# A change to a kernel

A Trainium2 kernel in Tile. Each change is traced through the code before it is run; then its result is given, and at the end why.

## The kernel

This version passes the check below. Parts that the changes do not touch are left out, as marked.

~~~python
from contextlib import ExitStack
import concourse.bass as bass
import concourse.tile as tile
from concourse import mybir
from concourse.masks import make_identity
from concourse._compat import with_exitstack
FP = mybir.dt.float32
AF = mybir.ActivationFunctionType
ALU = mybir.AluOpType
AX = mybir.AxisListType
PSUM = bass.MemoryType.PSUM
P = 128
NEG = -1.0e30
def steps(*gens):
    for g in gens:
        yield from g
@with_exitstack
def hybrid_block_kernel(ctx: ExitStack, tc: tile.TileContext, ins: dict, out: bass.AP):
    nc = tc.nc
    x = ins["x"]
    B, C, HW = x.shape
    W = 64
    NC = C // P
    TB = 512
    NT = TB // P
    NBI = HW // TB
    NB = B * NBI
    E = ins["w1b"].shape[0]
    WIN = 64
    GRP = C // 32
    SCALE = float(C) ** -0.5
    EPS = 1e-5
    XBUFS = 3
    TBUFS = 4
    XW = TB + 2 * W
    AHEAD = NBI
    FETCH = 2
    I32, U32 = mybir.dt.int32, mybir.dt.uint32
    ENG = mybir.EngineType
    GROUPS = (*[2] * 13, *[1] * 6)
    assert sum(GROUPS) == NB
    first_of = [sum(GROUPS[:k]) for k in range(len(GROUPS))]
    where = [(k, j) for k, n in enumerate(GROUPS) for j in range(n)]
    U = 2
    UP = U * P
    slots_of = [2 * n * TB // UP for n in GROUPS]
    slots_of[0] -= E - 1
    slots_of[-1] += 2 * (E - 1)
    assert slots_of[0] > 0
    first_slot = [sum(slots_of[:k]) for k in range(len(GROUPS) + 1)]
    SLOTS = max(slots_of)
    N = B * HW
    ROOM = N + UP
    RW = C + 2 * E
    IN_RANGE = "a slot's expert and row are computed on the chip from counts of a known sum"
    const = ctx.enter_context(tc.tile_pool(name="const", bufs=1))
    xsp = ctx.enter_context(tc.tile_pool(name="xsp", bufs=3))
    xp = ctx.enter_context(tc.tile_pool(name="xp", bufs=XBUFS))
    xtp = ctx.enter_context(tc.tile_pool(name="xtp", bufs=TBUFS))
    vp = ctx.enter_context(tc.tile_pool(name="vp", bufs=3))
    w1p = ctx.enter_context(tc.tile_pool(name="w1p", bufs=1))
    w2p = ctx.enter_context(tc.tile_pool(name="w2p", bufs=2))
    w3p = ctx.enter_context(tc.tile_pool(name="w3p", bufs=3))
    w4p = ctx.enter_context(tc.tile_pool(name="w4p", bufs=4))
    rowp = ctx.enter_context(tc.tile_pool(name="rowp", bufs=7))
    w1sp = ctx.enter_context(tc.tile_pool(name="w1sp", bufs=3))
    hbm = ctx.enter_context(tc.tile_pool(name="hbm", bufs=1, space=bass.MemoryType.DRAM))
    ps_a = ctx.enter_context(tc.tile_pool(name="ps_a", bufs=5, space=PSUM))
    ps_s = ctx.enter_context(tc.tile_pool(name="ps_s", bufs=3, space=PSUM))
    xt, xT = {}, {}
    def load_x(g):
        if g >= NB:
            return
        b, i = divmod(g, NBI)
        t = xp.tile([P, NC, XW], FP, tag="x", name=f"x_{g}")
        lo, hi = max(0, i * TB - W), min(HW, i * TB + TB + W)
        at = lo - (i * TB - W)
        nc.sync.dma_start(
            t[:, :, at : at + hi - lo], x[b, :, lo:hi].rearrange("(c p) n -> p c n", p=P)
        )
        xt[g] = t
    def load_xT(g):
        if g >= NB:
            return
        b, i = divmod(g, NBI)
        t = xtp.tile([P, NT, C], FP, tag="xT", name=f"xT_{g}")
        nc.sync.dma_start(
            t, ins["xT"][b, i * TB : (i + 1) * TB, :].rearrange("(t p) c -> p t c", p=P)
        )
        xT[g] = t
    xs_of, stats = {}, {}
    def load_xs(g):
        if g >= NB:
            return
        b, i = divmod(g, NBI)
        pool, tag = (xtp, "xT") if g < NBI and g % 3 else (xsp, "xs")
        t = pool.tile([P, NC, TB], FP, tag=tag, name=f"xs_{g}")
        nc.sync.dma_start(
            t, x[b, :, i * TB : (i + 1) * TB].rearrange("(c p) n -> p c n", p=P)
        )
        xs_of[g] = t
    def channel_stats(g):
        if g >= NB:
            return
        b, i = divmod(g, NBI)
        t = xs_of.pop(g)
        if i == 0:
            stats[b] = w2p.tile([P, NC, NBI, 6], FP, tag="stats", name=f"stats_{b}")
        for c in range(NC):
            inst = nc.vector.bn_stats(stats[b][:, c, i, :], t[:, c, :])
            if b:
                tc.keep_in_program_order(inst)
# ... lines 113 to 117 left out
    def load_const(name, shape, src):
        t = const.tile(shape, FP, tag=name, name=name)
        nc.scalar.dma_start(t, src)
        return t
    def proj_w(*names):
        t = w2p.tile([P, len(names), NC, C], FP, tag="xc", name=names[0])
        for n, name in enumerate(names):
            nc.scalar.dma_start(t[:, n], ins[name].rearrange("(c p) o -> p c o", p=P))
        return (t[:, n] for n in range(len(names)))
# ... lines 127 to 129 left out
    outb = const.tile([P, C], FP, tag="outb", name="outb")
    nc.scalar.dma_start(outb, ins["bo"].partition_broadcast(P))
    A = ins["WpT"].shape[1]
    wpr = const.tile([P, NC, A + E], FP, tag="wpr", name="wpr")
# ... lines 134 to 138 left out
    w1b = const.tile([P, E, F1 + NC], FP, tag="w1b", name="w1b")
    w2 = const.tile([P, E, NC, C], FP, tag="w2", name="w2")
    b2b = const.tile([P, E, C], FP, tag="b2b", name="b2b")
    def load_experts():
        nc.sync.dma_start(w1b, ins["w1b"].rearrange("e p n -> p e n"))
        for e in range(E):
            nc.sync.dma_start(w2[:, e], ins["w2"][e].rearrange("(c p) f -> p c f", p=P))
        nc.sync.dma_start(b2b, ins["b2"].partition_broadcast(P))
    ident = const.tile([P, P], FP, tag="ident", name="ident")
    make_identity(nc, ident)
    nhalf = const.tile([P, 4], FP, tag="nhalf", name="nhalf")
    nc.gpsimd.memset(nhalf, -0.5)
    gavg = const.tile([P, P], FP, tag="gavg", name="gavg")
# ... lines 152 to 155 left out
        base=0, pattern=[[-GRP, P // GRP], [0, GRP]], channel_multiplier=1,
# ... lines 157 to 159 left out
        base=GRP - 1, pattern=[[GRP, P // GRP], [0, GRP]], channel_multiplier=-1,
    )
    NK = 4 * W
    mask = const.tile([P, NK], FP, tag="mask", name="mask")
    nc.gpsimd.memset(mask, NEG)
    pads = const.tile([P, 3], FP, tag="pads", name="pads")
# ... lines 166 to 182 left out
    for n in range(4):
        t = const.tile([P, NK + 3], FP, tag=f"logits_{n}", name=f"logits_{n}")
        nc.gpsimd.tensor_copy(t[:, NK:], pads)
        logits.append(t)
    band = const.tile([P, P], FP, tag="band", name="band")
# ... lines 188 to 190 left out
        base=0, pattern=[[1, P]], channel_multiplier=-1,
    )
    nc.gpsimd.affine_select(
        out=band, in_=band, compare_op=ALU.is_ge, fill=0.0,
        base=WIN - 1, pattern=[[-1, P]], channel_multiplier=1,
    )
    bandl = const.tile([P, WIN], FP, tag="bandl", name="bandl")
    nc.gpsimd.memset(bandl, 1.0)
    nc.gpsimd.affine_select(
        out=bandl[0:WIN], in_=bandl[0:WIN], compare_op=ALU.is_ge, fill=0.0,
        base=0, pattern=[[1, WIN]], channel_multiplier=-1,
    )
    nc.gpsimd.affine_select(
        out=bandl[WIN:P], in_=bandl[WIN:P], compare_op=ALU.is_ge, fill=0.0,
        base=-1, pattern=[[-1, WIN]], channel_multiplier=1,
    )
    before_ = const.tile([P, P], FP, tag="before", name="before")
    nc.gpsimd.memset(before_, 1.0)
    nc.gpsimd.affine_select(
        out=before_, in_=before_, compare_op=ALU.is_gt, fill=0.0,
        base=0, pattern=[[1, P]], channel_multiplier=-1,
    )
    ones = const.tile([P, P], FP, tag="ones", name="ones")
    nc.gpsimd.memset(ones, 1.0)
    def iota(name, shape, pattern, base=0, by_partition=0):
        t = const.tile(shape, FP, tag=name, name=name)
        nc.gpsimd.iota(
            t, pattern=pattern, base=base, channel_multiplier=by_partition,
            allow_small_or_imprecise_dtypes=True,
        )
        return t
    favour = iota("favour", [P, NT, E], [[0, NT], [-1, E]], base=E)
    region = iota("region", [P, E], [[ROOM, E]])
    place = iota("place", [P, NT], [[P, NT]], by_partition=1)
    upto = const.tile([1, E, E], FP, tag="upto", name="upto")
    nc.gpsimd.memset(upto, 1.0)
    nc.gpsimd.affine_select(
        out=upto, in_=upto, compare_op=ALU.is_ge, fill=0.0,
        base=0, pattern=[[1, E], [-1, E]], channel_multiplier=0,
    )
    slot_no = iota("slot_no", [1, SLOTS], [[1, SLOTS]])
    slot_row = iota("slot_row", [1, SLOTS], [[UP, SLOTS]])
    given = const.tile([1, E], FP, tag="given", name="given")
    nc.gpsimd.memset(given, 0.0)
    base = const.tile([1, E + 1], FP, tag="base", name="base")
    nc.gpsimd.memset(base, float(E * ROOM))
    blank = const.tile([P, U, RW], FP, tag="blank", name="blank")
    nc.gpsimd.memset(blank, 0.0)
    nc.vector.tensor_scalar_add(
        blank[:, :, C + E :].bitcast(U32), place[:, 0:U].unsqueeze(2).to_broadcast([P, U, E]),
        float(N),
    )
    rows_in = hbm.tile([E * ROOM + UP, RW], FP, tag="rows_in", name="rows_in")
    def rows_at(at):
        return rows_in[bass.ds(at, UP), :].rearrange("(t p) r -> p t r", p=P)
    nc.sync.dma_start(rows_at(E * ROOM), blank)
    stored = [
        nc.sync.dma_start(
            out[N:, :].rearrange("(t p) c -> p t c", p=P), blank[:, :, 0:C]
        ).ins
    ]
    def rsqrt(out_, var, eps, n, name):
        ve = w4p.tile([P, 4], FP, tag="ve", name=f"ve_{name}")
        nc.vector.tensor_scalar_add(ve[:, :n], var, eps)
        nc.gpsimd.tensor_tensor(out_, ve[:, :n], nhalf[:, :n], ALU.pow)
    def rsqrt_v(out_, var, eps, n, name):
        def four(tag, dtype=FP):
            return w4p.tile([P, 4], dtype, tag=tag, name=f"{tag}_{name}")[:, :n]
        ve, guess, t = four("nve"), four("guess", I32), four("nt")
        nc.vector.tensor_scalar_add(ve, var, eps)
        nc.vector.tensor_single_scalar(guess, ve.bitcast(I32), 1, op=ALU.arith_shift_right)
        nc.vector.tensor_scalar(guess, guess, -1.0, float(0x5F3759DF), ALU.mult, ALU.add)
        y = guess.bitcast(FP)
        for last in (False, False, True):
            nc.vector.tensor_mul(t, y, y)
            nc.vector.scalar_tensor_tensor(t, t, -0.5, ve, ALU.mult, ALU.mult)
            new = out_ if last else y
            nc.vector.scalar_tensor_tensor(new, t, 1.5, y, ALU.add, ALU.mult)
    qk = const.tile([P, NC, C], FP, tag="qk", name="qk")
    qb = const.tile([P, NC], FP, tag="qb", name="qb")
    vo = const.tile([P, NC, C + 1], FP, tag="vo", name="vo")
    qbk = const.tile([P, 1], FP, tag="qbk", name="qbk")
    bqb = w3p.tile([P, 2, NC, P], FP, tag="xl_tok", name="bqb")
    for ci in range(NC):
        nc.gpsimd.tensor_copy(bqb[:, 0, ci, :], bq[:, ci : ci + 1].to_broadcast([P, P]))
        nc.gpsimd.tensor_copy(bqb[:, 1, ci, :], bv[:, ci : ci + 1].to_broadcast([P, P]))
    def product(dst, pairs, n, name):
        ps = ps_a.tile([P, n], FP, tag="a", name=f"pw_{name}")
        for k, (lhsT, rhs) in enumerate(pairs):
            nc.tensor.matmul(ps, lhsT, rhs, start=(k == 0), stop=(k == NC - 1))
        return ps
    for c in range(NC):
        cols = slice(c * P, (c + 1) * P)
        both = range(NC)
# ... lines 285 to 296 left out
    mean_c = const.tile([P, P], FP, tag="mean_c", name="mean_c")
# ... lines 298 to 302 left out
    def image_norm(b):
        mv = w2p.tile([P, NC, 2], FP, tag="imv", name=f"imv_{b}")
        for c in range(NC):
            nc.vector.bn_aggr(mv[:, c, :], stats[b][:, c].rearrange("p i s -> p (i s)"))
        mean = w2p.tile([P, NC], FP, tag="imean", name=f"imean_{b}")
        nc.vector.tensor_copy(mean, mv[:, :, 0])
        gm = ps_a.tile([P, NC], FP, tag="a", name=f"gm_{b}")
        nc.tensor.matmul(gm, gavg, mean, start=True, stop=True)
        spread = w2p.tile([P, NC], FP, tag="ispread", name=f"ispread_{b}")
# ... lines 312 to 314 left out
        gv = ps_a.tile([P, NC], FP, tag="a", name=f"gv_{b}")
        nc.tensor.matmul(gv, gavg, spread, start=True, stop=True)
        vc = w2p.tile([P, NC], FP, tag="ivc", name=f"ivc_{b}")
        nc.vector.scalar_tensor_tensor(vc, gv, EPS, mv[:, :, 1], ALU.mult, ALU.add)
        rc = w2p.tile([P, NC], FP, tag="irc", name=f"irc_{b}")
# ... lines 320 to 322 left out
    def produce(g):
# ... lines 324 to 342 left out
        v = vp.tile([P, NT, C + 1], FP, tag="v", name=f"v_{g}")
        vt[g] = v
        if i == 0:
            v0[b] = w1p.tile([P, C + 1], FP, tag="v0", name=f"v0_{b}")
        for j in range(0 if i == 0 else 1, NT + 1):
            ps = ps_a.tile([P, C + 1], FP, tag="a", name=f"psv_{g}_{j}")
# ... lines 349 to 357 left out
        first = v0[b] if i == 0 else vt[g - 1][:, NT - 1, :]
        qdotb = w2p.tile([P, NT], FP, tag="qdotb", name=f"qdotb_{g}")
        ct[g] = qdotb
        H = P // 2
# ... lines 362 to 368 left out
        q = w2p.tile([P, NC, TB], FP, tag="q", name=f"q_{g}")
        qt[g] = q
        for co in range(NC):
            ps = ps_a.tile([P, TB], FP, tag="a", name=f"psq_{g}_{co}")
            for ci in range(NC):
                nc.tensor.matmul(
                    ps, qk[:, ci, co * P : (co + 1) * P], t[:, ci, W : W + TB],
                    start=(ci == 0), stop=(ci == NC - 1),
                )
            nc.scalar.activation(q[:, co, :], ps, AF.Identity, bias=qb[:, co : co + 1])
            if co == NC - 1:
                tc.keep_in_program_order(nc.vector.tensor_add(
                    xT[g], xT[g], outb.unsqueeze(1).to_broadcast([P, NT, C])
                ))
            yield
    def token_norm(srcs, name, rsqrt=rsqrt):
        mv = w2p.tile([P, NT, 2], FP, tag="tmv", name=f"tmv_{name}")
        for t, src in enumerate(srcs):
            st = w4p.tile([P, 6], FP, tag="tst", name=f"tst_{name}_{t}")
            nc.vector.bn_stats(st, src)
            nc.vector.bn_aggr(mv[:, t, :], st)
        rstd = w2p.tile([P, NT], FP, tag="trstd", name=f"trstd_{name}")
        rsqrt(rstd, mv[:, :, 1], 1e-5, NT, name)
        return mv, rstd
    wxs, sums, table, norm1 = {}, {}, {}, {}
    hots, chosens, tokens = {}, {}, {}
    dispatched = {k: [] for k in range(len(GROUPS))}
    latest = []
    def paced(inst):
        if latest:
            tc.add_manual_dep(
                inst.ins, latest[-1].name,
                mybir.DependencyInfo(mybir.DependencyClass.Sync, mybir.DependencyReason.DATA),
                reason="pace of the indirect transfers",
            )
        return inst
    def attend(g):
        if g >= NB:
            return
        b, i = divmod(g, NBI)
        t_, v, q, x1T = xn.pop(g), vt[g], qt.pop(g), xT[g]
        first = v0[b] if i == 0 else vt[g - 1][:, NT - 1, :]
        def softmax(pair):
            top = w4p.tile([P, 2], FP, tag="stop", name=f"stop_{g}_{pair}")
            rows = []
            for u in range(2):
                t = pair + u
                ps = ps_a.tile([P, NK], FP, tag="a", name=f"pss_{g}_{t}")
                for ci in range(NC):
                    nc.tensor.matmul(
                        ps, q[:, ci, t * P : (t + 1) * P], t_[:, ci, t * P : t * P + NK],
                        start=(ci == 0), stop=(ci == NC - 1),
# ... lines 421 to 430 left out
            pe = w2p.tile([P, 2, NK + 3], FP, tag="pe", name=f"pe_{g}_{pair}")
            den = w4p.tile([P, 2], FP, tag="den", name=f"den_{g}_{pair}")
# ... lines 433 to 439 left out
        def apply(pair, pe, den):
            pt = ps_a.tile([P, 2, 2, P], FP, tag="a", name=f"ptp_{g}_{pair}")
# ... lines 442 to 444 left out
            pT = w2p.tile([P, 2, 2, P], FP, tag="pT", name=f"pT_{g}_{pair}")
            latest.append(nc.scalar.copy(pT, pt).ins)
            yield
            ps = ps_a.tile([P, 2, C], FP, tag="a", name=f"psc_{g}_{pair}")
# ... lines 449 to 468 left out
        norm1[g] = token_norm([x1T[:, t, :] for t in range(NT)], f"a{g}")
    def tail(g):
# ... lines 471 to 474 left out
        xc = w2p.tile([P, NC, TB], FP, tag="xc", name=f"xc_{g}")
        for c in range(NC):
            pt = ps_a.tile([P, TB], FP, tag="a", name=f"ptx_{g}_{c}")
            for t in range(NT):
                nc.tensor.transpose(
                    pt[:, t * P : (t + 1) * P], x1T[:, t, c * P : (c + 1) * P], ident
                )
            nc.scalar.copy(xc[:, c, :], pt)
        yield
        mv, rstd = norm1.pop(g)
        pj = w2p.tile([P, NT, A], FP, tag="pj", name=f"pj_{g}")
        y8 = w2p.tile([P, NT, E], FP, tag="y8", name=f"y8_{g}")
        for pair in range(0, NT, 2):
            ps = ps_a.tile([P, 2, A + E], FP, tag="a", name=f"psp_{g}_{pair}")
            for u in range(2):
                t = pair + u
                for ci in range(NC):
                    nc.tensor.matmul(
                        ps[:, u, :], xc[:, ci, t * P : (t + 1) * P], wpr[:, ci, :],
                        start=(ci == 0), stop=(ci == NC - 1),
                    )
            for u in range(2):
                t = pair + u
                nc.vector.scalar_tensor_tensor(
                    pj[:, t, :], ps[:, u, 0:A], rstd[:, t : t + 1], bp, ALU.mult, ALU.add
                )
            nc.vector.tensor_copy(y8[:, pair : pair + 2, :], ps[:, :, A:])
            yield
        nc.scalar.activation(pj, pj, AF.Tanh)
        nc.vector.tensor_mul(pj, pj, wg.unsqueeze(1).to_broadcast([P, NT, A]))
        z = w2p.tile([P, NT], FP, tag="z", name=f"z_{g}")
        nc.vector.tensor_reduce(z, pj, AX.X, ALU.add)
        yield
        wx = w2p.tile([P, NT, C + 1 + E], FP, tag="wx", name=f"wx_{g}")
        wxs[g] = wx
        nc.scalar.activation(z, z, AF.Exp, scale=-1.0)
        nc.vector.tensor_scalar_add(z, z, 1.0)
        nc.vector.reciprocal(wx[:, :, C], z)
        gr = w2p.tile([P, NT], FP, tag="gr", name=f"gr_{g}")
        nc.vector.tensor_mul(gr, wx[:, :, C], rstd)
        for t in range(NT):
            nc.vector.tensor_scalar(
                wx[:, t, 0:C], x1T[:, t, :], mv[:, t, 0:1], gr[:, t : t + 1],
                ALU.subtract, ALU.mult,
            )
        nc.vector.tensor_mul(
            wx[:, :, C + 1 :], y8, gr.unsqueeze(2).to_broadcast([P, NT, E])
        )
        yield
        wl = w1p.tile([P, NT, C + 1 + E], FP, tag="wl", name=f"wl_{g}")
        if i == 0:
            nc.vector.memset(wl[WIN:P, 0, :], 0.0)
        else:
            nc.scalar.copy(wl[WIN:P, 0, :], wxs[g - 1][WIN:P, NT - 1, :])
        nc.scalar.copy(wl[WIN:P, 1:NT, :], wx[WIN:P, 0 : NT - 1, :])
        nc.scalar.copy(wl[0:WIN], wx[0:WIN])
        yield
        t2 = x1T
        lg = w2p.tile([P, NT, E], FP, tag="lg", name=f"lg_{g}")
        for t in range(NT):
            ps = ps_a.tile([P, C + 1 + E], FP, tag="a", name=f"psw_{g}_{t}")
            nc.tensor.matmul(ps[0:WIN], bandl, wl[:, t, :], start=True, stop=True)
            nc.tensor.matmul(ps[WIN:P], band[:, WIN:P], wx[:, t, :], start=True, stop=True)
            rden = w4p.tile([P, 1], FP, tag="rden", name=f"rden_{g}_{t}")
            nc.vector.reciprocal(rden, ps[:, C : C + 1])
            nc.vector.scalar_tensor_tensor(
                t2[:, t, :], ps[:, 0:C], rden, x1T[:, t, :], ALU.mult, ALU.add
            )
            nc.vector.scalar_tensor_tensor(
                lg[:, t, :], ps[:, C + 1 :], rden, y8[:, t, :], ALU.mult, ALU.add
            )
            if t == 1:
                yield
        mv, rstd = token_norm([t2[:, t, :] for t in range(NT)], f"f{g}", rsqrt_v)
        tok = w3p.tile([P, NT, RW], FP, tag="xl_tok", name=f"tok_{g}")
        for t in range(NT):
            nc.vector.tensor_scalar(
                tok[:, t, 0:C], t2[:, t, :], mv[:, t, 0:1], rstd[:, t : t + 1],
                ALU.subtract, ALU.mult,
            )
        scale = w2p.tile([P, 2, NT], FP, tag="scale", name=f"scale_{g}")
        nc.vector.tensor_scalar_add(scale[:, 0, :], rstd, 1.0)
        nc.vector.scalar_tensor_tensor(
            scale[:, 1, :], mv[:, :, 0], -1.0, rstd, ALU.mult, ALU.mult
        )
        for t in range(NT):
# ... lines 561 to 566 left out
        ).ins
        tc.declare_no_dep(inst, group="adds", reason="sums of other blocks' rows")
        tc.add_to_no_dep_group("stores", inst)
        stored.append(inst)
        load_xT(g + TBUFS)
        yield
        all_e = [P, NT, E]
        hot = hots[g] = w2p.tile([P, 2, NT, E], FP, tag="hot", name=f"hot_{g}")
        comb = w2p.tile([P, 2, NT], FP, tag="comb", name=f"comb_{g}")
        best = w2p.tile([P, 2, NT], FP, tag="best", name=f"best_{g}")
        for c in range(2):
            nc.vector.tensor_reduce(best[:, c, :], lg, AX.X, ALU.max)
            at = w2p.tile(all_e, FP, tag="at", name=f"at_{g}_{c}")
            nc.vector.tensor_tensor(
                at, lg, best[:, c, :].unsqueeze(2).to_broadcast(all_e), ALU.is_ge
            )
            nc.vector.tensor_mul(at, at, favour)
            first = w2p.tile([P, NT], FP, tag="first", name=f"first_{g}_{c}")
            nc.vector.tensor_reduce(first, at, AX.X, ALU.max)
            nc.vector.tensor_tensor(
                hot[:, c], at, first.unsqueeze(2).to_broadcast(all_e), ALU.is_equal
            )
            if c == 0:
                nc.vector.scalar_tensor_tensor(lg, hot[:, 0], NEG, lg, ALU.mult, ALU.add)
        diff = w2p.tile([P, NT], FP, tag="diff", name=f"diff_{g}")
        nc.vector.tensor_sub(diff, best[:, 0, :], best[:, 1, :])
        nc.vector.tensor_mul(diff, diff, rstd)
        nc.scalar.activation(diff, diff, AF.Tanh, scale=0.5)
        nc.vector.tensor_scalar(comb[:, 0, :], diff, 0.5, 0.5, ALU.mult, ALU.add)
        nc.vector.tensor_scalar(comb[:, 1, :], diff, -0.5, 0.5, ALU.mult, ALU.add)
        chosen = w2p.tile([P, NT, E], FP, tag="chosen", name=f"chosen_{g}")
        nc.vector.tensor_add(chosen, hot[:, 0], hot[:, 1])
        weight = w2p.tile([P, 2, NT, E], FP, tag="weight", name=f"weight_{g}")
        nc.vector.tensor_mul(
            weight, hot, comb.unsqueeze(3).to_broadcast([P, 2, NT, E])
        )
        nc.vector.tensor_add(tok[:, :, C : C + E], weight[:, 0], weight[:, 1])
        nc.vector.tensor_scalar_add(
            tok[:, :, C + E :].bitcast(U32), place.unsqueeze(2).to_broadcast([P, NT, E]),
            float(g * TB),
        )
        chosens[g] = chosen
        tokens[g] = tok
        yield
    def ranks(g):
        if not 0 <= g < NB:
            return
        k, j = where[g]
        n_blocks = GROUPS[k]
        hot = hots.pop(g)
        chosen, tok = chosens.pop(g), tokens.pop(g)
        yield
        yield
        psk = ps_a.tile([P, 2, NT, E], FP, tag="a", name=f"psk2_{g}")
        flat = chosen.rearrange("p t e -> p (t e)")
        nc.tensor.matmul(
            psk[:, 0].rearrange("p t e -> p (t e)"), before_, flat, start=True, stop=True
        )
        nc.tensor.matmul(
            psk[:, 1].rearrange("p t e -> p (t e)"), ones, flat, start=True, stop=True
        )
        so_far = w2p.tile([P, NT + 1, E], FP, tag="so_far", name=f"so_far_{g}")
        nc.vector.tensor_copy(so_far[:, 0, :], region if g == 0 else sums[g - 1][:, NT, :])
        for t in range(NT):
            nc.vector.tensor_add(so_far[:, t + 1, :], so_far[:, t, :], psk[:, 1, t, :])
        sums[g] = so_far
        row = w2p.tile([P, NT, E], FP, tag="row", name=f"row_{g}")
        nc.vector.tensor_add(row, psk[:, 0], so_far[:, 0:NT, :])
        own = w2p.tile([P, 2, NT, E], FP, tag="own", name=f"own_{g}")
        nc.vector.tensor_mul(own, hot, row.unsqueeze(1).to_broadcast([P, 2, NT, E]))
        rowf = w2p.tile([P, 2, NT], FP, tag="rowf", name=f"rowf_{g}")
        nc.vector.tensor_reduce(rowf, own, AX.X, ALU.add)
        rows = w3p.tile([P, 2, NT], U32, tag="rows", name=f"rows_{g}")
        nc.vector.tensor_copy(rows, rowf)
        yield
        def dispatch(inst):
            for i in range(k + 1):
                tc.declare_no_dep(
                    inst, group=f"dispatch_{i}", reason="no two tokens have one row"
                )
            tc.declare_no_dep(inst, group="fetch", reason="fetched rows are not written again")
            tc.add_to_no_dep_group(f"dispatch_{k}", inst)
            dispatched[k].append(inst)
            return inst
        def give(t, c):
            return nc.gpsimd.indirect_dma_start(
                out=rows_in[:, :],
                out_offset=bass.IndirectOffsetOnAxis(ap=rows[:, c, t : t + 1], axis=0),
                in_=tok[:, t, :], in_offset=None,
            )
        for t in range(NT):
            for c in range(2):
                if not first_of[3] <= g < NB - 2:
                    give_rows(0, k)
                    dispatch(paced(give(t, c)).ins)
                else:
                    waiting.append((k, lambda t=t, c=c: in_turn(
                        dispatch(give(t, c).ins), adds[-1:], given_rows
                    )))
            yield
        if j < n_blocks - 1:
            return
        n_slots, final = slots_of[k], g == NB - 1
        if final:
            pad = w2p.tile([1, E], I32, tag="pad", name=f"pad_{k}")
            nc.vector.tensor_copy(pad, so_far[0:1, NT, :])
            for e in range(E):
                at = nc.values_load(
                    pad[0:1, e : e + 1], engines=[ENG.SP], min_val=0, max_val=E * ROOM - UP,
                    skip_runtime_bounds_check_because=IN_RANGE,
                )
                dispatch(nc.sync.dma_start(rows_at(at), blank).ins)
            yield
        def small(name, shape=(1, E), dtype=FP):
            return w1p.tile(list(shape), dtype, tag=name, name=f"{name}_{k}")
        full = small("full", dtype=I32)
        nc.vector.scalar_tensor_tensor(
            full, so_far[0:1, NT, :], float(UP - 1) if final else 0.0, region[0:1],
            ALU.add, ALU.subtract,
        )
        nc.vector.tensor_single_scalar(full, full, UP.bit_length() - 1, op=ALU.arith_shift_right)
        slots, ends, end, start = small("slots"), small("ends", (1, E, E)), small("end"), small("start")
        nc.vector.tensor_copy(slots, full)
        nc.vector.tensor_sub(slots, slots, given)
        nc.vector.tensor_mul(ends, upto, slots.unsqueeze(1).to_broadcast([1, E, E]))
        nc.vector.tensor_reduce(end, ends, AX.X, ALU.add)
        nc.vector.tensor_sub(start, end, slots)
        step = small("step")
        nc.vector.tensor_sub(base[:, 0:E], given, start)
        nc.vector.scalar_tensor_tensor(
            base[:, 0:E], base[:, 0:E], float(UP), region[0:1], ALU.mult, ALU.add
        )
        nc.vector.tensor_sub(step, base[:, 1:], base[:, 0:E])
        yield
        nc.vector.tensor_scalar(start, start, -1.0, float(n_slots), ALU.mult, ALU.add)
        nc.vector.scalar_tensor_tensor(start, start, 0.0, slots, ALU.max, ALU.min)
        nc.vector.tensor_add(given, given, start)
        by_e = [1, n_slots, E]
        past = w1p.tile([1, SLOTS, E], FP, tag="past", name=f"past_{k}")[:, 0:n_slots]
        nc.vector.tensor_tensor(
            past, slot_no[:, 0:n_slots].unsqueeze(2).to_broadcast(by_e),
            end.unsqueeze(1).to_broadcast(by_e), ALU.is_ge,
        )
        which = small("which", (1, SLOTS))[:, 0:n_slots]
        nc.vector.tensor_reduce(which, past, AX.X, ALU.add)
        tab = table[k] = w3p.tile([1, 2, SLOTS], I32, tag="tab", name=f"tab_{k}")
        nc.vector.tensor_scalar_min(tab[:, 0, 0:n_slots], which, float(E - 1))
        yield
        nc.vector.tensor_mul(past, past, step.unsqueeze(1).to_broadcast(by_e))
        first_row = small("first_row", (1, SLOTS))[:, 0:n_slots]
        nc.vector.tensor_reduce(first_row, past, AX.X, ALU.add)
        nc.vector.scalar_tensor_tensor(
            first_row, first_row, base[:, 0:1], slot_row[:, 0:n_slots], ALU.add, ALU.add
        )
        nc.vector.tensor_scalar_min(tab[:, 1, 0:n_slots], first_row, float(E * ROOM))
        ready.append(k)
        yield
    ready = []
    adds = []
    waiting, given_rows = [], []
    def in_turn(inst, others, own):
        for d in others:
            tc.add_manual_dep(
                inst, d.name,
                mybir.DependencyInfo(
                    mybir.DependencyClass.NoSync, mybir.DependencyReason.SCHED_ONLY
                ),
                reason="order of the indirect transfers",
            )
        own.append(inst)
    def give_rows(n, k=None):
        while waiting and (n > 0 or k is not None and waiting[0][0] <= k):
            waiting.pop(0)[1]()
            n -= 1
    def experts():
        total = first_slot[-1]
        of = [(k, n) for k in range(len(GROUPS)) for n in range(slots_of[k])]
        def load(m, what, engines, most):
            k, n = of[m]
            return nc.values_load(
                table[k][0:1, what, n : n + 1], engines=list(engines), min_val=0,
                max_val=most, skip_runtime_bounds_check_because=IN_RANGE,
            )
        def expert_of(m, engines=(ENG.PE, ENG.DVE)):
            return load(m, 0, engines, E - 1)
        def fetch(m):
# ... lines 753 to 756 left out
            xs = rowp.tile([P, U, RW], FP, tag="xs", name=f"sx_{m}")
# ... lines 758 to 763 left out
            for d in dispatched[k]:
                tc.add_manual_dep(
# ... lines 766 to 770 left out
        def matrix(m):
            e = expert_of(m, [ENG.Activation])
            w1s = w1sp.tile([P, F1 + NC], FP, tag="w1s", name=f"w1s_{m}")
            nc.scalar.copy(w1s, w1b[:, e, :])
            return w1s
        def pixels(m, xs):
            pt = ps_s.tile([P, NC, UP], FP, tag="s", name=f"ptx_{m}")
            for c in range(NC):
                for t in range(U):
                    nc.tensor.transpose(
                        pt[:, c, t * P : (t + 1) * P], xs[:, t, c * P : (c + 1) * P], ident
                    )
            xc = w2p.tile([P, NC, UP], FP, tag="sxc", name=f"xc_{m}")
            nc.scalar.copy(xc, pt)
            return xc
        def hidden(m, w1s, xc):
            ps = ps_s.tile([P, NC, UP], FP, tag="s", name=f"psh_{m}")
            for f in range(NC):
                for ci in range(NC):
                    o = ci * C + f * P
                    nc.tensor.matmul(
                        ps[:, f, :], w1s[:, o : o + P], xc[:, ci, :],
                        start=(ci == 0), stop=(ci == NC - 1),
                    )
            h = w2p.tile([P, NC, UP], FP, tag="sh", name=f"h_{m}")
            for f in range(NC):
                inst = nc.scalar.activation(
                    h[:, f, :], ps[:, f, :], AF.Gelu, bias=w1s[:, F1 + f : F1 + f + 1]
                )
            latest.append(inst.ins)
            return h
        def output(m, e, h, xs):
            ps = ps_s.tile([P, U, C], FP, tag="s", name=f"psy_{m}")
            ys = xs[:, :, 0:C]
            done[m] = xs
            for t in range(U):
                for f in range(NC):
                    nc.tensor.matmul(
                        ps[:, t, :], h[:, f, t * P : (t + 1) * P], w2[:, e, f, :],
                        start=(f == 0), stop=(f == NC - 1),
                    )
                nc.vector.tensor_add(ys[:, t, :], ps[:, t, :], b2b[:, e, :])
                nc.vector.tensor_scalar_mul(
                    ys[:, t, :], ys[:, t, :], xs[:, t, bass.ds(e + C, 1)]
                )
                yield
        def add(m, xs):
            k, n = of[m]
            behind = adds[-U:]
            if n == 0:
                at = 1 + sum(GROUPS[:k])
                behind = behind + stored[0 if k == 0 else at : at + GROUPS[k]]
            for t in range(U):
                inst = nc.gpsimd.indirect_dma_start(
                    out=out, out_offset=bass.IndirectOffsetOnAxis(
                        ap=xs[:, t, C + E : C + E + 1].bitcast(U32), axis=0
                    ),
                    in_=xs[:, t, 0:C], in_offset=None, compute_op=ALU.add,
                ).ins
                tc.declare_no_dep(
                    inst, group="stores", keep=behind, reason="rows of a later group's blocks"
                )
                tc.declare_no_dep(
                    inst, group="adds", keep=behind, reason="behind the slot before, no other"
                )
                for d in behind:
                    tc.add_manual_dep(
                        inst, d.name,
                        mybir.DependencyInfo(
                            mybir.DependencyClass.Sync, mybir.DependencyReason.DATA
                        ),
                        reason="sums of one row",
                    )
                tc.add_to_no_dep_group("adds", inst)
                in_turn(inst, given_rows[-2:], [])
                adds.append(inst)
            give_rows(2)
        raw = {m: fetch(m) for m in range(FETCH)}
# ... lines 849 to 866 left out
    STEPS, LAG = {NB: 14, NB + 1: 8}, 0.35
    begins = [at + 2 + LAG for at in first_of[1:]] + [NB + 2.0]
    knots = [(at, max(0, n - FETCH - 1)) for at, n in zip(begins, first_slot)]
    stream, done = experts(), 0
    def follow(at):
        nonlocal done
        due = 0
        for (a, m), (b, n) in zip(knots, knots[1:]):
            if at >= a:
                due = m + (n - m) * min(1.0, (at - a) / (b - a))
        while done < 2 * U * due:
            done += 1
            next(stream, None)
# ... lines 880 to 897 left out
def kernel(**inputs):
# ... lines 899 to 901 left out
    def chunks(v):
        return np.moveaxis(v.reshape(*v.shape[:-1], -1, P), -1, 0)
    x = np.asarray(inputs["x"])
    B, C, H, W = x.shape
# ... lines 906 to 928 left out
    }
    nc = bacc.Bacc("TRN2", target_bir_lowering=False, num_devices=1)
    arrays, aps = {}, {}
    for name, a in laid.items():
        a = np.ascontiguousarray(a)
        arrays[f"in_{name}"] = a
        aps[name] = nc.dram_tensor(f"in_{name}", a.shape, FP, kind="ExternalInput").ap()
    out = nc.dram_tensor("out", (B * H * W + 2 * P, C), FP, kind="ExternalOutput").ap()
    with tile.TileContext(nc) as tc:
        hybrid_block_kernel(tc, aps, out)
    r = run_bass_kernel_spmd(nc, [arrays], core_ids=[0])
    return np.moveaxis(r.results[0]["out"][: B * H * W].reshape(B, H, W, C), -1, 1)
~~~

## The check

Each version is built for the chip and then run in the instruction-level simulator with its race detector on. The run must end, and the outputs must be finite and agree with the reference within bounds. A version can fail by a data race, a semaphore race, a deadlock, NaN or inf, wrong values, a read of memory that it has not written, or a refusal by the build. The simulator fills memory that was never written with NaN and refuses most reads of bytes that still belong to an earlier tile. Tile gives a tile its slot at its first write; tiles of one tag take their slots in the order in which the code first writes them, while other ready work may be reordered; a deadlock over slots is found when the kernel is built. The race detector takes semaphore waits and drains, with what follows from them, as order. Queue order serves between TensorE's matmuls and transposes, except in the row-tile case below; on another engine it does not order a compute instruction's write after an earlier compute instruction's read, whatever the distance. It also counts as data races, when nothing orders them, two engines on one PSUM bank and 32-partition quadrant, reads included; two matmuls from different row tiles of one tiling mode into one bank and quadrant; and two Pool instructions in which different Q7 cores both read or both write the same 16 partitions, the cores being counted from each operand's start partition. A wait on an engine's compute instruction covers its earlier compute instructions. Most reads of SBUF or PSUM bytes last written under another tensor's name are refused, padding included.

## Change 1, to the kernel above

~~~diff
--- before.py
+++ after.py
@@ -37,20 +37,22 @@
     FETCH = 2
     I32, U32 = mybir.dt.int32, mybir.dt.uint32
     ENG = mybir.EngineType
-    GROUPS = (*[2] * 13, *[1] * 6)
+    GROUPS = (3, *[2] * 11, *[1] * 7)
     assert sum(GROUPS) == NB
     first_of = [sum(GROUPS[:k]) for k in range(len(GROUPS))]
     where = [(k, j) for k, n in enumerate(GROUPS) for j in range(n)]
     U = 2
     UP = U * P
     slots_of = [2 * n * TB // UP for n in GROUPS]
-    slots_of[0] -= E - 1
-    slots_of[-1] += 2 * (E - 1)
+    slots_of[0] -= E
+    slots_of[-1] += 2 * E
     assert slots_of[0] > 0
     first_slot = [sum(slots_of[:k]) for k in range(len(GROUPS) + 1)]
     SLOTS = max(slots_of)
     N = B * HW
-    ROOM = N + UP
+    PAD = P + E
+    ROOM = N // 2 + 2 * P
+    HALF = E * ROOM + P
     RW = C + 2 * E
     IN_RANGE = "a slot's expert and row are computed on the chip from counts of a known sum"
     const = ctx.enter_context(tc.tile_pool(name="const", bufs=1))
@@ -220,7 +222,12 @@
         )
         return t
     favour = iota("favour", [P, NT, E], [[0, NT], [-1, E]], base=E)
-    region = iota("region", [P, E], [[ROOM, E]])
+    region = const.tile([P, U, E], FP, tag="region", name="region")
+    for k in range(U):
+        nc.gpsimd.iota(
+            region[:, k, :], pattern=[[ROOM, E]], base=k * HALF, channel_multiplier=0,
+            allow_small_or_imprecise_dtypes=True,
+        )
     place = iota("place", [P, NT], [[P, NT]], by_partition=1)
     upto = const.tile([1, E, E], FP, tag="upto", name="upto")
     nc.gpsimd.memset(upto, 1.0)
@@ -229,7 +236,7 @@
         base=0, pattern=[[1, E], [-1, E]], channel_multiplier=0,
     )
     slot_no = iota("slot_no", [1, SLOTS], [[1, SLOTS]])
-    slot_row = iota("slot_row", [1, SLOTS], [[UP, SLOTS]])
+    slot_row = iota("slot_row", [1, SLOTS], [[P, SLOTS]])
     given = const.tile([1, E], FP, tag="given", name="given")
     nc.gpsimd.memset(given, 0.0)
     base = const.tile([1, E + 1], FP, tag="base", name="base")
@@ -240,9 +247,9 @@
         blank[:, :, C + E :].bitcast(U32), place[:, 0:U].unsqueeze(2).to_broadcast([P, U, E]),
         float(N),
     )
-    rows_in = hbm.tile([E * ROOM + UP, RW], FP, tag="rows_in", name="rows_in")
+    rows_in = hbm.tile([U * HALF, RW], FP, tag="rows_in", name="rows_in")
     def rows_at(at):
-        return rows_in[bass.ds(at, UP), :].rearrange("(t p) r -> p t r", p=P)
+        return rows_in.rearrange("(t n) r -> n t r", t=U)[bass.ds(at, P)]
     nc.sync.dma_start(rows_at(E * ROOM), blank)
     stored = [
         nc.sync.dma_start(
@@ -390,8 +397,12 @@
         rstd = w2p.tile([P, NT], FP, tag="trstd", name=f"trstd_{name}")
         rsqrt(rstd, mv[:, :, 1], 1e-5, NT, name)
         return mv, rstd
-    wxs, sums, table, norm1 = {}, {}, {}, {}
-    hots, chosens, tokens = {}, {}, {}
+    wl = const.tile([P, NT + 1, C + 1 + E], FP, tag="wl", name="wl")
+    sums, table, norm1 = {}, {}, {}
+    hots, chosens, tokens, pairs_of = {}, {}, {}, {}
+    PAIRS = E * (E - 1) // 2
+    earlier = const.tile([P, PAIRS], FP, tag="earlier", name="earlier")
+    nc.vector.memset(earlier, 0.0)
     dispatched = {k: [] for k in range(len(GROUPS))}
     latest = []
     def paced(inst):
@@ -505,8 +516,7 @@
         z = w2p.tile([P, NT], FP, tag="z", name=f"z_{g}")
         nc.vector.tensor_reduce(z, pj, AX.X, ALU.add)
         yield
-        wx = w2p.tile([P, NT, C + 1 + E], FP, tag="wx", name=f"wx_{g}")
-        wxs[g] = wx
+        wx = w1p.tile([P, NT, C + 1 + E], FP, tag="wx", name=f"wx_{g}")
         nc.scalar.activation(z, z, AF.Exp, scale=-1.0)
         nc.vector.tensor_scalar_add(z, z, 1.0)
         nc.vector.reciprocal(wx[:, :, C], z)
@@ -521,13 +531,12 @@
             wx[:, :, C + 1 :], y8, gr.unsqueeze(2).to_broadcast([P, NT, E])
         )
         yield
-        wl = w1p.tile([P, NT, C + 1 + E], FP, tag="wl", name=f"wl_{g}")
         if i == 0:
             nc.vector.memset(wl[WIN:P, 0, :], 0.0)
         else:
-            nc.scalar.copy(wl[WIN:P, 0, :], wxs[g - 1][WIN:P, NT - 1, :])
-        nc.scalar.copy(wl[WIN:P, 1:NT, :], wx[WIN:P, 0 : NT - 1, :])
-        nc.scalar.copy(wl[0:WIN], wx[0:WIN])
+            nc.scalar.copy(wl[WIN:P, 0, :], wl[WIN:P, NT, :])
+        nc.scalar.copy(wl[WIN:P, 1:, :], wx[WIN:P])
+        nc.scalar.copy(wl[0:WIN, 0:NT, :], wx[0:WIN])
         yield
         t2 = x1T
         lg = w2p.tile([P, NT, E], FP, tag="lg", name=f"lg_{g}")
@@ -594,8 +603,24 @@
         nc.scalar.activation(diff, diff, AF.Tanh, scale=0.5)
         nc.vector.tensor_scalar(comb[:, 0, :], diff, 0.5, 0.5, ALU.mult, ALU.add)
         nc.vector.tensor_scalar(comb[:, 1, :], diff, -0.5, 0.5, ALU.mult, ALU.add)
-        chosen = w2p.tile([P, NT, E], FP, tag="chosen", name=f"chosen_{g}")
-        nc.vector.tensor_add(chosen, hot[:, 0], hot[:, 1])
+        chosen = w2p.tile([P, NT, 2, E], FP, tag="chosen", name=f"chosen_{g}")
+        nc.vector.tensor_add(
+            chosen, *(hot[:, c].unsqueeze(2).to_broadcast([P, NT, 2, E]) for c in range(2))
+        )
+        both = w2p.tile([P, NT, PAIRS], FP, tag="both", name=f"both_{g}")
+        H, D = E // 2, E // 2 - 1
+        at = chosen[:, :, 0, :]
+        ahead = bass.AP(at.tensor, at.offset + 1, [*at.ap[0:2], [1, D], [1, E]])
+        nc.vector.tensor_mul(
+            both[:, :, 0 : D * E].rearrange("p t (d e) -> p t d e", e=E),
+            at.unsqueeze(2).to_broadcast([P, NT, D, E]), ahead,
+        )
+        nc.vector.tensor_mul(both[:, :, D * E :], at[:, :, 0:H], at[:, :, H:])
+        upto_t = w2p.tile([P, NT + 1, PAIRS], FP, tag="upto_t", name=f"upto_t_{g}")
+        nc.vector.memset(upto_t[:, 0, :], 0.0)
+        for t in range(NT):
+            nc.vector.tensor_add(upto_t[:, t + 1, :], upto_t[:, t, :], both[:, t, :])
+        pairs_of[g] = both, upto_t
         weight = w2p.tile([P, 2, NT, E], FP, tag="weight", name=f"weight_{g}")
         nc.vector.tensor_mul(
             weight, hot, comb.unsqueeze(3).to_broadcast([P, 2, NT, E])
@@ -616,24 +641,51 @@
         hot = hots.pop(g)
         chosen, tok = chosens.pop(g), tokens.pop(g)
         yield
-        yield
-        psk = ps_a.tile([P, 2, NT, E], FP, tag="a", name=f"psk2_{g}")
-        flat = chosen.rearrange("p t e -> p (t e)")
-        nc.tensor.matmul(
-            psk[:, 0].rearrange("p t e -> p (t e)"), before_, flat, start=True, stop=True
-        )
-        nc.tensor.matmul(
-            psk[:, 1].rearrange("p t e -> p (t e)"), ones, flat, start=True, stop=True
-        )
-        so_far = w2p.tile([P, NT + 1, E], FP, tag="so_far", name=f"so_far_{g}")
-        nc.vector.tensor_copy(so_far[:, 0, :], region if g == 0 else sums[g - 1][:, NT, :])
+        both, upto_t = pairs_of.pop(g)
+        psr = ps_a.tile([P, PAIRS], FP, tag="a", name=f"psk0_{g}")
+        nc.tensor.matmul(psr, ones, earlier, start=True, stop=False)
+        nc.tensor.matmul(psr, before_, upto_t[:, NT, :], start=False, stop=True)
+        yield
+        nc.vector.tensor_add(earlier, earlier, upto_t[:, NT, :])
+        seen = w1p.tile([P, NT, PAIRS], FP, tag="seen", name=f"seen_{g}")
+        nc.vector.tensor_add(
+            seen, upto_t[:, 0:NT, :], psr.unsqueeze(1).to_broadcast([P, NT, PAIRS])
+        )
+        nc.vector.tensor_mul(seen, seen, both)
+        odd = w2p.tile([P, NT], FP, tag="odd", name=f"odd_{g}")
+        nc.vector.tensor_reduce(odd, seen, AX.X, ALU.add)
+        odd_i = w2p.tile([P, NT], I32, tag="odd_i", name=f"odd_i_{g}")
+        nc.vector.tensor_copy(odd_i, odd)
+        nc.vector.tensor_single_scalar(odd_i, odd_i, 1, op=ALU.bitwise_and)
+        nc.vector.tensor_copy(odd, odd_i)
+        by_colour = w2p.tile([P, NT, U, E], FP, tag="by_colour", name=f"by_colour_{g}")
+        nc.vector.tensor_mul(
+            by_colour[:, :, 1, :], chosen[:, :, 0, :], odd.unsqueeze(2).to_broadcast([P, NT, E])
+        )
+        nc.vector.tensor_sub(by_colour[:, :, 0, :], chosen[:, :, 0, :], by_colour[:, :, 1, :])
+        yield
+        psk = ps_a.tile([P, 2, NT, U * E], FP, tag="a", name=f"psk2_{g}")
+        flat = by_colour.rearrange("p t k e -> p (t k e)")
+        for n, lhsT in enumerate((before_, ones)):
+            nc.tensor.matmul(
+                psk[:, n].rearrange("p t e -> p (t e)"), lhsT, flat, start=True, stop=True
+            )
+        so_far = w2p.tile([P, NT + 1, U * E], FP, tag="so_far", name=f"so_far_{g}")
+        nc.vector.tensor_copy(
+            so_far[:, 0, :],
+            sums[g - 1][:, NT, :] if g else region.rearrange("p k e -> p (k e)"),
+        )
         for t in range(NT):
             nc.vector.tensor_add(so_far[:, t + 1, :], so_far[:, t, :], psk[:, 1, t, :])
         sums[g] = so_far
-        row = w2p.tile([P, NT, E], FP, tag="row", name=f"row_{g}")
+        row = w2p.tile([P, NT, U * E], FP, tag="row", name=f"row_{g}")
         nc.vector.tensor_add(row, psk[:, 0], so_far[:, 0:NT, :])
+        nc.vector.tensor_mul(row, row, by_colour.rearrange("p t k e -> p t (k e)"))
+        nc.vector.tensor_add(row[:, :, 0:E], row[:, :, 0:E], row[:, :, E:])
         own = w2p.tile([P, 2, NT, E], FP, tag="own", name=f"own_{g}")
-        nc.vector.tensor_mul(own, hot, row.unsqueeze(1).to_broadcast([P, 2, NT, E]))
+        nc.vector.tensor_mul(
+            own, hot, row[:, :, 0:E].unsqueeze(1).to_broadcast([P, 2, NT, E])
+        )
         rowf = w2p.tile([P, 2, NT], FP, tag="rowf", name=f"rowf_{g}")
         nc.vector.tensor_reduce(rowf, own, AX.X, ALU.add)
         rows = w3p.tile([P, 2, NT], U32, tag="rows", name=f"rows_{g}")
@@ -668,23 +720,31 @@
             return
         n_slots, final = slots_of[k], g == NB - 1
         if final:
-            pad = w2p.tile([1, E], I32, tag="pad", name=f"pad_{k}")
+            pad = w2p.tile([1, U * E], I32, tag="pad", name=f"pad_{k}")
             nc.vector.tensor_copy(pad, so_far[0:1, NT, :])
-            for e in range(E):
+            H = PAD // U
+            for e in range(U * E):
                 at = nc.values_load(
-                    pad[0:1, e : e + 1], engines=[ENG.SP], min_val=0, max_val=E * ROOM - UP,
+                    pad[0:1, e : e + 1], engines=[ENG.SP], min_val=0, max_val=U * HALF - PAD,
                     skip_runtime_bounds_check_because=IN_RANGE,
                 )
-                dispatch(nc.sync.dma_start(rows_at(at), blank).ins)
+                dispatch(nc.sync.dma_start(
+                    rows_in[bass.ds(at, PAD), :].rearrange("(t p) r -> p t r", p=H), blank[0:H]
+                ).ins)
             yield
         def small(name, shape=(1, E), dtype=FP):
             return w1p.tile(list(shape), dtype, tag=name, name=f"{name}_{k}")
+        count = small("count", (1, U, E))
+        nc.vector.scalar_tensor_tensor(
+            count.rearrange("p k e -> p (k e)"), so_far[0:1, NT, :],
+            float(P - 1) if final else 0.0, region[0:1].rearrange("p k e -> p (k e)"),
+            ALU.add, ALU.subtract,
+        )
         full = small("full", dtype=I32)
-        nc.vector.scalar_tensor_tensor(
-            full, so_far[0:1, NT, :], float(UP - 1) if final else 0.0, region[0:1],
-            ALU.add, ALU.subtract,
-        )
-        nc.vector.tensor_single_scalar(full, full, UP.bit_length() - 1, op=ALU.arith_shift_right)
+        nc.vector.tensor_tensor(
+            full, count[:, 0], count[:, 1], ALU.max if final else ALU.min
+        )
+        nc.vector.tensor_single_scalar(full, full, P.bit_length() - 1, op=ALU.arith_shift_right)
         slots, ends, end, start = small("slots"), small("ends", (1, E, E)), small("end"), small("start")
         nc.vector.tensor_copy(slots, full)
         nc.vector.tensor_sub(slots, slots, given)
@@ -694,7 +754,7 @@
         step = small("step")
         nc.vector.tensor_sub(base[:, 0:E], given, start)
         nc.vector.scalar_tensor_tensor(
-            base[:, 0:E], base[:, 0:E], float(UP), region[0:1], ALU.mult, ALU.add
+            base[:, 0:E], base[:, 0:E], float(P), region[0:1, 0], ALU.mult, ALU.add
         )
         nc.vector.tensor_sub(step, base[:, 1:], base[:, 0:E])
         yield
@@ -816,11 +876,10 @@
                 yield
         def add(m, xs):
             k, n = of[m]
-            behind = adds[-U:]
-            if n == 0:
-                at = 1 + sum(GROUPS[:k])
-                behind = behind + stored[0 if k == 0 else at : at + GROUPS[k]]
+            at = 1 + sum(GROUPS[:k])
+            first = stored[0 if k == 0 else at : at + GROUPS[k]] if n == 0 else []
             for t in range(U):
+                behind = adds[-U:][:1] + first
                 inst = nc.gpsimd.indirect_dma_start(
                     out=out, out_offset=bass.IndirectOffsetOnAxis(
                         ap=xs[:, t, C + E : C + E + 1].bitcast(U32), axis=0
~~~

### Trace

1. The hunks in order.
- `GROUPS` becomes (3, 2×11, 1×7); `slots_of[0] -= E`, `slots_of[-1] += 2 * E`; new `PAD`, `HALF`; `ROOM = N // 2 + 2 * P`.
- `region` becomes [P, U, E], two Pool iotas.
- `slot_row` steps by P.
- `rows_in` has U·HALF rows; `rows_at` takes P rows from each half.
- Persistent const tiles `wl` [P, NT+1, C+1+E] and `earlier` [P, PAIRS].
- `wx` moves from w2p to w1p; `wxs` goes.
- The carry reads `wl[WIN:P, NT, :]`.
- `chosen` doubled; new `both`, `upto_t`, hand-built AP `ahead`.
- `ranks`: new `psr` (ps_a, tag "a"), `seen`, `odd`, `odd_i`, `by_colour`; `psk`, `so_far`, `row` widen to U·E.
- Final padding: U·E DMAs of PAD rows; `count`, `full` by min or max.
- `base` scales by P.
- `add`: `behind` is formed per t.

2. Numbers. 3+22+7 = 32 = NB, equal to the old 26+6; N = 32·512 = 16384. NT = 4, C = 256, NC = 2. E is not printed; the name `y8` suggests 8, and the old assert `8 - (E-1) > 0` gives E ≤ 8. With E = 8: slots_of[0] = 12−8 = 4, pairs 8, singles 4, last 4+16 = 20 = SLOTS. Total 128+8 = 136. ROOM = 8448, HALF = 67712, PAD = 136, PAIRS = 28. Row numbers stay below 135424, exact in fp32.

3. `wl`. At g = 0 `memset(wl[WIN:P, 0, :], 0.0)`, then slices 1..4 of the upper partitions from `wx[WIN:P]`, and slices 0..3 of the lower. The matmul reads `wl[:, t, :]`, t < 4, all written. For i > 0 slice 4 of the upper half holds the previous block's last tile, written under the same name, and the copy reads it before the overwrite. The Trainium skill, "VectorE: DVE Perf Modes", warns that the DRAIN does not make a same-engine read-after-write safe; here the read and the overwrite overlap on one tile, so Tile tracks the WAR and emits the wait. `wx` has no reader left beyond its own `tail`, so one buffer serves.

4. `ahead`. Does it leave `chosen`? `at.ap` is [partition, [2E, NT], [1, E]]; the element read is 1+d+e, at most 1+2+7 = 10 < 16, inside the doubled row. Columns 0..23 cover circular distances 1..3, columns 24..27 distance 4 (`at[:, :, 0:H]` times `at[:, :, H:]`). That is 28 pairs, each once, so every token has one 1 in `both`. Later dims step along the partition only. All operands are SBUF from partition 0.

5. `psr`. `start=True` with `ones, earlier`, then `start=False` with `before_`, same 28 columns, own tile and bank. `earlier` is zeroed by the memset before g = 0. The add to `earlier` after the yield follows the matmul's read through a tracked WAR. Could holding `psr` across a yield exhaust tag "a"? `tail` steps between allocate and release their tiles, with five slots; `psr` is read in the next step and released. The interleaving lines 880 to 897 are left out. `psk` is 2·4·16·4 = 512 bytes; two single-matmul groups on disjoint columns, as the Trainium skill, "PSUM — Partial Sum Buffer", allows, since `first_mm` clears bits and not data. Each VectorE op has one PSUM input at most.

6. Colours. `seen` = tokens of the same pair in earlier blocks + earlier partitions + earlier t of the partition: a running rank per pair, so colours alternate within each pair. An expert belongs to 7 pairs, each with colour 0 ahead by 0 or 1: 0 ≤ c0 − c1 ≤ 7. Then c0 ≤ (16384+7)/2 < 8196, and 8196+136 < ROOM. `bitwise_and` on I32 stands beside an `arith_shift_right` of the same form; the Trainium skill, "DVE: scalar operands, raw-bit mode, write accounting and state across instructions", gives AND as exact in bit mode. `row` times `by_colour`, folded, leaves the row of the token's colour for each chosen expert; both choices share a colour. The fold writes columns 0:8 from 0:8 and 8:16, a two-source op with exact in-place overlap.

7. Slot supply. Non-final: full = floor(min/128). After T tokens, Σ min ≥ (2T − 28·2)/2 = T − 28 (c0 − c1 sums to at most 56). Σ floor ≥ (T − 28 − 8·127)/128 = T/128 − 8.16. The cumulative budget is T/128 − 8, so a shortfall of one slot is possible in an extreme case. Such a slot has `past` all ones, row = `base[E]` + slot_row, clamped by `min` to E·ROOM, the blank rows. `rows_at(E * ROOM)` covers 67584..67711 in both halves, exactly the end of HALF. Final: Σ ceil(max/128) ≤ (16384+28+1016)/128 = 136.16, so ≤ 136; the final group offers given-complement 20, total 136, with one short only if an extreme shortfall and an extreme need coincide. Random inputs sit far from that.

8. Padding. Final slots read up to ceil(max/128)·128 in both halves. For the smaller colour the gap is at most 7+127 = 134 ≤ PAD = 136, so every fetched row is written. H = 68; `blank[0:68]` is [68, 2, RW], matching the view; its index column holds N + place, 16384..16384+128+67, inside `out`. `at` maximum: 2·HALF − 136 exceeds any `so_far`. Do the 16 blank DMAs race? They pass through `dispatch`, as the 8 did, and their rows are disjoint: each starts past its own region's tokens and ends before the next.

9. `fetch` is partly left out; its source view is not printed. The diff does not touch it, and `rows_at` keeps the shape [P, U, RW] of `xs`.

10. `add`. Slot m, t = 0: adds ends [.., (m−1,0), (m−1,1)]; `adds[-2:][:1]` = (m−1,0). At t = 1: [.., (m−1,1), (m,0)] gives (m−1,1). At m = 0, t = 0 it is empty; at m = 0, t = 1, adds = [(0,0)], `adds[-2:][:1]` = (0,0), an extra harmless wait. Two chains result, one per colour. Token rows of different chains are disjoint, since both copies of a token share a colour. Do blank rows collide across chains? The full `blank` has t = 0 rows N+0..127 and t = 1 rows N+128..255, disjoint. The padding differs: `(t p)` with p = 68 writes row at+j with index N+j for j < 68 and N+128+(j−68) for j ≥ 68, the same in both halves.

11. Following that. Final slot of expert e: colour 0 region fetches padding j = 0.. with indices N+0.., added by (m,0). Colour 1 region fetches padding j = 0.. with the same N+0.., added by (m,1). `declare_no_dep(inst, group="adds", keep=behind)` removes the edge between them, and `behind` of (m,1) is (m−1,1) only. `in_turn(inst, given_rows[-2:], [])` is NoSync. Both are accumulating DMAs into row N of `out` with nothing between. Unless a count is a multiple of 128, both halves have padding; with 8 experts this is close to certain. Even a pure blank slot's t = 0 rows N.. meet colour 1 padding j < 68. Could a transitive wait order them? Both read `xs` and issue back to back; the wait on (m−1,1) lies between, and it does not cover (m,0). The rows are discarded, so values are unharmed, but the accesses overlap unordered.

12. Weighing. Space grows by about 2 KiB (`wl` +1 KiB, `wx` −4 KiB, new small tiles), with no total to form. Steps 3 to 9 close. Step 11 stands: unordered accumulates on the rows from N in the last group. The forecast is a data race there, provided the detector follows the actual indices; a pass is the alternative.

Verdict before the run: it fails with a data race (chance of passing: 27 in 100).

### Result

The version failed with a data race.

~~~text
RaceCondition: Single-core race (core 0)
READ(out) without proper synchronization with prior op WRITE(out) that updates DMASW0_49 to 992, but this READ only waited on DMASW0_49 >= 976. Both are SDMA packets (numbered per (queue, engine) ring, over the whole run, in the order their producers registered them): prior is packet #488 on SWDGE queue 0 (qPoolDynamic) engine 8; current is packet #489 on SWDGE queue 0 (qPoolDynamic) engine 8: same ring (engine 8), but no packet from #488 up to (not including) #489 carries DMB, and a bit on the later packet itself orders nothing before it. Remedy: DMB on the earlier packet (or one between them [cut]
Prior Instruction I-17078 :  PL DMACopy wait:S[DVE_49]>=5047 out=[dt.float32@out_set:[[256, 16640], [1, 256]]] in=[dt.float32@sx_116_16830_set:[[544, 128], [1, 256]], dt.uint32@sx_116_16830_set+264:[[544, 128], [1, 1]], R[Pool_last_index_17076]] queue=qPoolDynamic mode=Copy oob_is_err=True cce_op=AluOpType.add single_packet=False ant_dge_precooked=False  update:S[DMASW0_49]+=16
Current Instruction I-17081 :  PL DMACopy wait:S[DVE_49]>=5049 out=[dt.float32@out_set:[[256, 16640], [1, 256]]] in=[dt.float32@sx_116_16830_set+272:[[544, 128], [1, 256]], dt.uint32@sx_116_16830_set+536:[[544, 128], [1, 1]], R[Pool_last_index_17079]] queue=qPoolDynamic mode=Copy oob_is_err=True cce_op=AluOpType.add single_packet=False ant_dge_precooked=False  update:S[DMASW1_49]+=16
~~~

## Trying a fix

Step 11 found this. Slot 116 = 136 - 20 opens the last group; I-17078 adds its t = 0 half, I-17081, at `sx_116` + 272, its t = 1 half. Both halves' padding likely carries indices from N. Each colour must pad into its own 128 rows, as the initial `blank` rows already do.

~~~diff
--- before.py
+++ after.py
@@ -723,5 +723,4 @@
             pad = w2p.tile([1, U * E], I32, tag="pad", name=f"pad_{k}")
             nc.vector.tensor_copy(pad, so_far[0:1, NT, :])
-            H = PAD // U
             for e in range(U * E):
                 at = nc.values_load(
@@ -729,7 +728,8 @@
                     skip_runtime_bounds_check_because=IN_RANGE,
                 )
-                dispatch(nc.sync.dma_start(
-                    rows_in[bass.ds(at, PAD), :].rearrange("(t p) r -> p t r", p=H), blank[0:H]
-                ).ins)
+                for row0, n in ((at, P), (at + P, PAD - P)):
+                    dispatch(nc.sync.dma_start(
+                        rows_in[bass.ds(row0, n), :], blank[0:n, e // E, :]
+                    ).ins)
             yield
         def small(name, shape=(1, E), dtype=FP):
~~~

Colour 0 pads into N to N+127 and colour 1 into N+128 to N+255, so the two chains no longer meet. Any 128 consecutive padding rows still carry distinct indices, since the last 8 repeat the first with period 128. No SBUF is added; padding DMAs rise from 16 to 32, on disjoint rows. What remains is the register sum `at + P`, of a form used at `e + C`, and a hidden fault in the last 20 slots. A pass is likely. Chance of passing: 84 in 100.

The patched version passed the check.

The pass, with the pair still unordered and only padding indices changed, bears out the `likely`: the shared rows were padding, as the printed `blank[0:H]` gave. The patch cures the fault, by disjoint rows and not by added waits; it was not run on a chip. It also ends step 11's overlap with a blank slot's t = 0 rows, not tested alone. It gives up single 136-row padding copies; waits in `add` would also do.

## Why change 1 failed

The skill page "DMA: Bandwidth & Descriptors" gives the rule: an accumulate reads its destination and writes it later, and one queue does not order two of them; only the completion semaphore does. Before the change the pair was unordered too, but one run of UP `blank` rows gave a slot distinct indices.

A chip could lose an addition on each shared row, but `[: B * H * W]` discards those rows.

The trace in hindsight. Step 11 decided it, from the indices in step 10.

Step 7 is false at "a shortfall of one slot is possible": T/128 is whole, so a whole sum of at least T/128 − 8.16 is at least T/128 − 8, the budget.

Step 11 is false at "`behind` of (m,1) is (m−1,1) only": for `n == 0` it also holds `first`. Slot 116 is such a slot; those stores do not order the pair.

Step 2 guessed E = 8; offset 272 = 256 + 2E confirms it, and 16640 rows confirm N = 16384. Steps 5 and 9 rested on left-out lines. Step 12 is false at "about 2 KiB": with E = 8 the printed tiles add about 1.1 KiB per partition, which decides nothing. Its doubt is settled: the detector follows the actual indices, since it reported this pair and passed the patched version, where the pair has no more order than before.

To carry over. When a change splits indirect accumulating DMAs into chains that no longer wait on each other, check that the destination indices are disjoint across the chains, padding and blank rows included, or that a wait on the completion semaphore orders the DMAs that share one. The same rows of a filler tile copied into both halves carry the same indices into both.
